# A change to a kernel

A Trainium2 kernel in Tile. Each change is traced through the code before it is run; then its result is given, and at the end why.

## The inputs

The reference program's inputs, by name, type and shape:

~~~text
L0_attn_x: float32 [4, 512, 1024]
L0_attn_w_qkv: float32 [1536, 1024]
L0_attn_b_qkv: float32 [1536]
L0_attn_w_o: float32 [1024, 1024]
L0_attn_b_o: float32 [1024]
L0_ffn_gate_w: float32 [8, 1024]
L0_ffn_base_w: float32 [1024, 1024]
L0_ffn_base_b: float32 [1024]
L0_ffn_lora_A: float32 [8, 16, 1024]
L0_ffn_lora_B: float32 [8, 1024, 16]
~~~

## The kernel

This version passes the check below. Parts that the changes do not touch are left out, as marked.

~~~python
import heapq
import math
from contextlib import ExitStack
from functools import partial
import concourse.bass as bass
import concourse.tile as tile
from concourse import mybir
from concourse.masks import make_causal_mask, make_identity
from concourse._compat import with_exitstack
F32 = mybir.dt.float32
AF = mybir.ActivationFunctionType
ALU = mybir.AluOpType
AX = mybir.AxisListType
P = 128
HEADS, KV_HEADS, HD = 32, 8, 32
GROUP = HEADS // KV_HEADS
E, R = 8, 16
LORA_SCALE = 2.0
EPS = 1e-5
MASKED = -1e30
QUADS = P // HD
SIGNAL = 0.1
FILL = 0.3
TILING = 0.4
PAIRED = 0.55
SAFE = 0.6
class Task:
    def __init__(self, at=None):
        self.at, self.then = at, []
    def finish(self, at):
        self.at = at
        then, self.then = self.then, []
        for f in then:
            f()
class Slots:
    def __init__(self, n):
        self.free, self.queue = [0.0] * n, []
    def take(self):
        task = Task()
        if self.free and not self.queue:
            task.finish(heapq.heappop(self.free))
        else:
            self.queue.append(task)
        return task
    def give(self, at):
        if self.queue:
            self.queue.pop(0).finish(at)
        else:
            heapq.heappush(self.free, at)
class Op:
    def __init__(self, urgent, **on):
        self.urgent, self.on = urgent, on
        self.ready = self.seq = self.resume = None
class Step:
    def __init__(self, us, issue, needs=(), bank=False, soon=()):
        self.us, self.issue, self.needs = us, issue, list(needs) + list(soon)
        self.tiled = False
        self.bank, self.soon = bank, soon
        self.done = Task()
class Order:
    ENGINES = ("dve", "act", "pool", "sp")
    def __init__(self, banks):
        self.now = self.at = 0.0
        self.free = dict.fromkeys(self.ENGINES, 0.0)
        self.waiting = {e: [] for e in self.ENGINES}
        self.seq = 0
        self.banks = banks
    def start(self, chain, at=0.0):
        task = Task()
        self._go_on(chain, task, at)
        return task
    def _go_on(self, chain, task, at):
        outer, self.at = self.at, at
        self._goes_on(chain, task, at)
        self.at = outer
    def _goes_on(self, chain, task, at):
# ... lines 77 to 85 left out
        elif isinstance(what, float):
            self._go_on(chain, task, at + what)
        else:
            tasks = [what] if isinstance(what, Task) else what
            left = [t for t in tasks if t.at is None]
            if not left:
# ... lines 92 to 94 left out
            def one_more():
                count[0] -= 1
                if not count[0]:
                    self._go_on(chain, task, max([at] + [t.at for t in tasks]))
# ... lines 99 to 120 left out
    def run(self, until):
        while True:
            what = self._next()
            if what is None or what[0] > until:
                return
            start, e, op = what
            for other in op.on:
                self.waiting[other].remove(op)
            us, issue = op.on[e]
            issue()
            self.free[e] = start + us
            op.resume(start + us + SIGNAL)
    def _ready(self, step):
        at = 0.0
        for t in step.needs:
            if t.at is None:
                return None
            at = max(at, t.at)
        if step.bank:
            if not self.banks.free:
                return None
            at = max(at, self.banks.free[0])
        return at
    def _take(self, step):
        if step.bank:
            heapq.heappop(self.banks.free)
        step.issue()
    def _is_ready(self, step):
        at = self._ready(step)
        return at is not None and at <= self.now
    def _comes(self, step):
        return all(t.at is not None for t in step.needs if t not in step.soon)
    def _choice(self, scores, values, lanes):
        later, ready, last = [], [], []
        score = scores[0] if scores else None
        value = values[0] if values and values[0].tiled else None
        waiting = []
        if score is not None and value is not None:
# ... lines 159 to 162 left out
        for lane in lanes:
# ... lines 164 to 167 left out
            if at <= self.now:
                if any(lane is w for w in waiting):
                    last.append(lane)
                elif at + SAFE <= self.now:
                    return lane, None
                else:
                    ready.append(lane)
        if ready or last:
# ... lines 176 to 220 left out
):
    nc = tc.nc
    NT, D = x.shape
    S = rope.shape[0]
    NQ = S // P
    ND = D // P
    NH = D // 512
    T = NT // P
    QKV = w_qkv.shape[1]
    KVD = KV_HEADS * HD
    NKT = KVD // P
    GL = E + E * R
    PSUM = bass.MemoryType.PSUM
    QSCALE = 1.0 / math.sqrt(HD)
    BANKS, SOFT, RING = 4, 8, 16
    const = ctx.enter_context(tc.tile_pool(name="const", bufs=1))
    xpool = ctx.enter_context(tc.tile_pool(name="xpool", bufs=1))
    acts = ctx.enter_context(tc.tile_pool(name="acts", bufs=2))
    ropes = ctx.enter_context(tc.tile_pool(name="ropes", bufs=1))
    qpool = ctx.enter_context(tc.tile_pool(name="qpool", bufs=8))
    kvpool = ctx.enter_context(tc.tile_pool(name="kvpool", bufs=3))
    soft = ctx.enter_context(tc.tile_pool(name="soft", bufs=SOFT))
    weights = ctx.enter_context(tc.tile_pool(name="weights", bufs=RING))
    small = ctx.enter_context(tc.tile_pool(name="small", bufs=2))
    ps_sc = ctx.enter_context(tc.tile_pool(name="ps_sc", bufs=1, space=PSUM))
    ps = ctx.enter_context(tc.tile_pool(name="ps", bufs=BANKS, space=PSUM))
    dram = ctx.enter_context(tc.tile_pool(name="dram", bufs=1, space=bass.MemoryType.DRAM))
# ... lines 248 to 253 left out
    order = Order(banks)
    start = order.start
    def dve(us, urgent, issue):
        return Op(urgent, dve=(us, issue))
    def act(us, urgent, issue):
        return Op(urgent, act=(us, issue))
    def pool(us, urgent, issue):
        return Op(urgent, pool=(us, issue))
    def sp(us, issue, urgent=0):
        return Op(urgent, sp=(us, issue))
    def copy(n, out, in_):
        return Op(
            0,
            act=(0.15 + n * 0.00085, lambda: nc.scalar.copy(out(), in_())),
            dve=(0.15 + n * 0.00105, lambda: nc.vector.tensor_copy(out(), in_())),
        )
    def combine(urgent, out, in0, in1, op, engines=("dve", "pool")):
        def issue(engine):
            engine.tensor_tensor(out=out(), in0=in0(), in1=in1(), op=op)
        on = {"dve": (0.68, partial(issue, nc.vector)), "pool": (1.3, partial(issue, nc.gpsimd))}
        return Op(urgent, **{e: on[e] for e in engines})
    ident = const.tile([P, P], F32, name="ident")
    make_identity(nc, ident)
    cmask = const.tile([P, P], F32, name="cmask")
    make_causal_mask(nc, cmask, MASKED)
    earlier = const.tile([P, E, E], F32, name="earlier")
    nc.gpsimd.memset(earlier, 1.0)
    nc.gpsimd.affine_select(
        out=earlier,
        in_=earlier,
        compare_op=ALU.is_gt,
        fill=0.0,
        base=0,
        pattern=[[1, E], [-1, E]],
        channel_multiplier=0,
    )
    neg_half = const.tile([P, 1], F32, name="neg_half")
    nc.gpsimd.memset(neg_half, -0.5)
    wkv_sb = const.tile([P, ND, 2 * KVD], F32, name="wkv_sb")
    rope_sb = const.tile([P, NQ, 2, HD], F32, name="rope_sb")
    bqkv_sb = const.tile([P, QKV], F32, name="bqkv_sb")
    bo_sb = const.tile([P, D], F32, name="bo_sb")
    wgl_sb = const.tile([P, ND, GL], F32, name="wgl_sb")
    wlora_sb = const.tile([P, D], F32, name="wlora_sb")
    bbase_sb = const.tile([P, D], F32, name="bbase_sb")
    LANDS = 2.0
    RATE = 370.0
    loaded = {}
    def load(name, kb, out, in_):
        loaded[name] = Task()
        return name, kb, out, in_
    def loads(what):
        def lands(name):
            yield LANDS
            loaded[name].finish(order.at)
        for name, kb, out, in_ in what:
            yield sp(kb / RATE, lambda: nc.sync.dma_start(out=out, in_=in_))
            start(lands(name), order.at)
    plain = {"q": w_qkv, "o": w_o, "f": w_base}
    mixed = {name: dram.tile([D, D], F32, name=f"mixed_{name}") for name in plain}
    has_mixed = {(name, c): Task() for name in plain for c in range(ND // 2)}
    biases = {
        "q": bqkv_sb,
        "o": bo_sb,
        "f": bbase_sb,
    }
    bias_steps = {name: const.tile([P, 512], F32, name=f"bias_step_{name}") for name in plain}
    has_bias = {name: Task() for name in plain}
    def mix(chunks):
        lo, hi = slice(0, 512), slice(512, D)
        for name, c in [(name, c) for name in plain for c in chunks]:
            w = plain[name]
            a_rows, b_rows = (slice((k + c) * P, (k + c + 1) * P) for k in (0, ND // 2))
            pair = []
            for rows in (a_rows, b_rows):
                yield w_slots.take()
                def bring():
                    pair.append(
                        xpool.tile([P, D], F32, tag="wide", bufs=4, name=f"mix_{name}_{c}")
                    )
                    nc.sync.dma_start(out=pair[-1], in_=w[rows, :D])
                yield sp(P * D * 4 / 1024 / RATE, bring, 1)
            yield LANDS
            a, b = pair
            for out, in0, in1 in (
                (a[:, lo], a[:, hi], a[:, lo]),
                (a[:, hi], b[:, hi], a[:, hi]),
                (b[:, hi], b[:, hi], a[:, lo]),
                (b[:, lo], b[:, lo], b[:, hi]),
            ):
                yield combine(4, lambda: out, lambda: in0, lambda: in1, ALU.subtract)
            for rows, t in ((a_rows, a), (b_rows, b)):
                yield sp(
                    P * D * 4 / 1024 / RATE,
                    lambda: nc.sync.dma_start(out=mixed[name][rows, :], in_=t),
                    1,
                )
            yield LANDS
            has_mixed[name, c].finish(order.at)
            for _ in pair:
                w_slots.give(order.at)
    def bias_step(name):
        yield loaded["b", name]
        b = biases[name]
        yield combine(
            4, lambda: bias_steps[name], lambda: b[:, 512:D], lambda: b[:, :512], ALU.subtract
        )
        has_bias[name].finish(order.at)
    class Piece:
        def __init__(self, in_, after, uses):
            self.in_, self.after, self.left, self.here = in_, after, uses, Task()
        def used(self, done):
            yield done
            self.left -= 1
            if not self.left:
                piece_slots.give(order.at)
    pieces = []
    def block(name, of, h, k, uses=1):
        new = []
        for c in range(ND // 2):
            at = (h * ND // 2 + c) * P
            after = has_mixed[name, c] if of is mixed else Task(0.0)
            new.append(Piece(of[name][at : at + P, k * 512 : (k + 1) * 512], after, uses))
        pieces.extend(new)
        return new
    def bring_pieces():
        def lands(piece):
            yield LANDS
            piece.here.finish(order.at)
        for k, piece in enumerate(pieces):
            yield piece.after
            yield piece_slots.take()
            def issue():
                piece.sb = weights.tile([P, 512], F32, tag="piece", name=f"piece_{k}")
                nc.sync.dma_start(out=piece.sb, in_=piece.in_)
            yield sp(P * 512 * 4 / 1024 / RATE, issue)
            start(lands(piece), order.at)
    class Norm:
        def __init__(self, name, urgent):
            self.name, self.urgent = name, urgent
            self.stats = None
        def half(self, src, h):
            if self.stats is None:
                self.stats = small.tile(
                    [P, NH, 6], F32, tag="stats", bufs=4, name=f"stats_{self.name}"
                )
            cols = slice(h * 512, (h + 1) * 512)
            yield dve(
                0.69,
                self.urgent,
                lambda: nc.vector.bn_stats(out=self.stats[:, h, :], in_=src()[:, cols]),
            )
        def scale(self):
            name = self.name
            def aggr():
                self.mv = small.tile([P, 2], F32, tag="mv", bufs=4, name=f"mv_{name}")
                nc.vector.bn_aggr(out=self.mv, in_=self.stats)
            def eps():
                self.veps = small.tile([P, 1], F32, tag="veps", bufs=4, name=f"veps_{name}")
                nc.vector.tensor_scalar_add(self.veps, self.mv[:, 1:2], EPS)
            def root():
                self.rstd = small.tile([P, 1], F32, tag="rstd", bufs=4, name=f"rstd_{name}")
                nc.gpsimd.tensor_tensor(out=self.rstd, in0=self.veps, in1=neg_half, op=ALU.pow)
# ... lines 417 to 419 left out
        def apply(self, dst, src, h):
            cols = slice(h * 512, (h + 1) * 512)
            yield dve(
                0.7,
                self.urgent,
                lambda: nc.vector.tensor_scalar(
# ... lines 426 to 428 left out
                    self.rstd,
                    ALU.subtract,
                    ALU.mult,
                ),
            )
    def add_half(y, z, h, urgent, either=False):
        cols = slice(h * 512, (h + 1) * 512)
        engines = ("dve", "pool") if either else ("pool",)
        yield combine(
            urgent, lambda: y()[:, cols], lambda: y()[:, cols], lambda: z()[:, cols], ALU.add, engines
        )
    def transposes(dst, src, halves, name, slot):
        steps, ready = [], []
        for h in range(NH):
            ready.append(Task())
            def issue(h=h):
                pt = ps.tile([P, 4, P], F32, tag="ps", name=f"pt_{name}_{h}")
                for c in range(4):
                    at = (4 * h + c) * P
                    nc.tensor.transpose(pt[:, c, :], src()[:, at : at + P], ident)
                def end():
                    yield step.done
                    yield copy(512, lambda: dst()[:, 4 * h : 4 * h + 4, :], lambda: pt)
                    banks.give(order.at)
                    ready[h].finish(order.at)
                step = steps_of[h]
                start(end(), order.now)
# ... lines 456 to 458 left out
    def project(lhsT, w, n, name, needs, take):
        acc = []
        steps = []
        def issue(c):
            if not acc:
                acc.append(ps.tile([P, 512], F32, tag="ps", name=f"acc_{name}"))
            last = c == len(needs) - 1
            nc.tensor.matmul(
                acc[0][:, :n], lhsT=lhsT(c), rhs=w(c), start=(c == 0), stop=last
            )
            if last:
                start(take(acc[0], steps_of[c].done), order.now)
        for c in range(len(needs)):
            us = 0.858 if n == 512 else 0.24
            steps.append(Step(us, partial(issue, c), needs[c], bank=(c == 0)))
        steps_of = list(steps)
        return steps
    def with_pieces(used, steps):
        for piece, step in zip(used, steps):
            start(piece.used(step.done))
        return steps
    def whole(name, tok_name, k, lhsT, ready, take, room, used=None, more=None):
        used = used or block(name, plain, 0, k) + block(name, plain, 1, k)
        needs = [[ready[c // 4], used[c].here] for c in range(ND)]
        needs[0] += room
        if more:
            needs.append(more[2])
        return with_pieces(
            used,
            project(
                lambda c: lhsT()[:, c, :] if c < ND else more[0](),
                lambda c: used[c].sb if c < ND else more[1],
                512,
                f"{name}_{tok_name}_{k}",
# ... lines 493 to 497 left out
    def seven(name, pair_name, tiles, ready, out, room, ended, free, more=None):
        a, b = tiles
        H = ND // 2
# ... lines 501 to 503 left out
        def part(k):
            return lambda: s[k]
        before = parts_taken[-1]
        parts_taken.append(Task())
        def parts(taken):
            yield before
            for k, in0, in1, op, wants in (
                (1, of_b[0], of_b[1], ALU.add, ready[1]),
                (2, part(1), of_a[0], ALU.subtract, ready[0][:1]),
                (3, of_a[0], of_b[0], ALU.subtract, []),
                (4, of_a[1], part(2), ALU.subtract, ready[0][1:]),
            ):
                yield wants
                yield part_slots.take()
                s[k] = acts.tile([P, H, P], F32, tag="part", bufs=4, name=f"s{k}_{name}_{pair_name}")
                yield combine(2, part(k), in0, in1, op)
                has_s[k].finish(order.at)
            taken.finish(order.at)
# ... lines 522 to 525 left out
        blocks = (
            (of_a[0], ready[0][0], plain, 0, 0),
            (part(2), has_s[2], mixed, 1, 1),
            (of_a[1], ready[0][1], plain, 1, 0),
            (part(1), has_s[1], mixed, 0, 0),
            (part(4), has_s[4], plain, 1, 1),
            (part(3), has_s[3], mixed, 0, 1),
            (of_b[1], ready[1][1], mixed, 1, 0),
# ... lines 534 to 545 left out
        def take(k, acc, when):
            in1, to, then = ends[k]
            yield when
            if k in releases:
                part_slots.give(order.at)
            if k == 2:
                free(0, order.at)
            if k == 6:
                free(1, order.at)
            if k:
                yield done[k - 1]
            if k == 0 or k == 3:
                yield has_bias[name]
            yield dve(0.69, 0, lambda: nc.vector.tensor_add(to(), acc, in1()))
            banks.give(order.at)
            if then is not None:
                into, what = then
                yield combine(1, into, into, what, ALU.add)
            done[k].finish(order.at)
            if k in finished:
                start(ended(*finished[k]), order.at)
        steps = []
        for k, (lhs, wants, of, h, half) in enumerate(blocks):
            used = block(name, of, h, half)
            needs = [[wants, piece.here] for piece in used]
            if not k:
                needs[0] += room
            extra = more[k] if more and k in more else None
            if extra:
                needs.append(extra[2])
            def lhsT(c, lhs=lhs, extra=extra):
                return lhs()[:, c, :] if c < H else extra[0]()
            def w(c, used=used, extra=extra):
                return used[c].sb if c < H else extra[1]
            steps += with_pieces(
                used,
# ... lines 582 to 584 left out
    def rotate(raw, n, i, name):
        nh, half = n // HD, HD // 2
        yield turn_slots.take()
        turn = ropes.tile([P, 512], F32, tag="turn", name=f"turn_{name}")
        raw3, turn3 = (a[:, :n].rearrange("p (h d) -> p h d", d=HD) for a in (raw, turn))
        for a, b in ((0, half), (half, 0)):
            sin = rope_sb[:, i, 1, a : a + half].unsqueeze(1).to_broadcast([P, nh, half])
            yield dve(
                0.1 + n * 0.00065,
                2,
                lambda: nc.vector.tensor_tensor(
                    out=turn3[:, :, a : a + half],
                    in0=raw3[:, :, b : b + half],
                    in1=sin,
                    op=ALU.mult,
# ... lines 600 to 613 left out
    def new_raw(name):
        return ropes.tile([P, 512], F32, tag="raw", bufs=6, name=f"raw_{name}")
    class Sequence:
        def __init__(self, b):
            self.kT = [None] * NKT
            self.kT_taken = [kT_slots.take() for _ in range(NKT)]
            self.has_k, self.v, self.has_v = {}, {}, {}
            self.b = b
            self.left = [NQ * GROUP] * NKT
            self.left_v = NQ * ND
        def k_tile(self, kt):
            if self.kT[kt] is None:
                self.kT[kt] = kvpool.tile([P, S], F32, tag="kT", name=f"kT_{self.b}_{kt}")
            return self.kT[kt]
    class Tokens:
        def __init__(self, t):
            self.t, self.i = t, t % NQ
            self.qT, self.has_q = {}, [Task() for _ in range(NH)]
            self.has_y, self.h_half = Task(), [Task() for _ in range(NH)]
            self.aT, self.has_aT = None, [Task() for _ in range(ND)]
            self.aT_taken, self.hT_taken, self.w_taken = Task(), Task(), Task()
            self.low_done = Task()
            self.q_left = [GROUP] * NH
            self.seq = None
    class Job:
        def __init__(self, tok, name, has_k=True, has_q=True):
            self.tok, self.name, self.has_k, self.has_q = tok, name, has_k, has_q
            self.issued, self.in_x = Task(), [Task() for _ in range(NH)]
            self.xn = self.tile = None
            self.left = has_k + has_q
        def xnT(self):
            if self.tile is None:
                self.tile = acts.tile([P, ND, P], F32, tag="xnT", name=f"T_xn_{self.name}")
            return self.tile
        def read(self, at):
            self.left -= 1
            if not self.left:
                xnT_slots.give(at)
    tokens = [Tokens(t) for t in range(T)]
    first = T - NQ
    line = tokens[:first] + tokens[first + 1 :] + [tokens[first]]
# ... lines 655 to 657 left out
    for n, tok in enumerate(line):
        tok.before = line[n - 1] if n else None
        tok.last = n == T - 1
    pairs = [line[n : n + 2] for n in range(0, T, 2)]
    def load_x(job):
        yield xa_slots.take()
        if job is not jobs[0]:
            yield has_wk
        rows = slice(job.tok.t * P, (job.tok.t + 1) * P)
        job.xn = xpool.tile([P, D], F32, tag="xa", bufs=1, name=f"xa_{job.name}")
        def lands(h):
            yield LANDS
            job.in_x[h].finish(order.at)
# ... lines 671 to 678 left out
    def load_y(tok):
        yield y_slots.take()
        yield has_rest
        def issue():
            tok.y = xpool.tile([P, D], F32, tag="y", bufs=2, name=f"y_{tok.t}")
            nc.sync.dma_start(out=tok.y, in_=x[tok.t * P : (tok.t + 1) * P, :])
        yield sp(P * D * 4 / 1024 / RATE, issue)
        yield LANDS
        tok.has_y.finish(order.at)
    def normed_x(job):
        norm = Norm(f"1_{job.name}", 3)
        halves = [Task() for _ in range(NH)]
        def normed():
            for h in range(NH):
                yield job.in_x[h]
                yield from norm.half(lambda: job.xn, h)
            yield from norm.scale()
            for h in range(NH):
                yield from norm.apply(lambda: job.xn, lambda: job.xn, h)
                halves[h].finish(order.at)
        start(normed())
        taken = Task()
        def take_slot():
            yield halves[0]
            yield xnT_slots.take()
            taken.finish(order.at)
        start(take_slot())
        turns, job.ready = transposes(job.xnT, lambda: job.xn, halves, f"xn_{job.name}", taken)
        def free_x():
            yield [s.done for s in turns]
            xa_slots.give(order.at)
        start(free_x())
        return turns
    def keys_values(job):
        tok, seq = job.tok, job.tok.seq
        t, i = tok.t, tok.i
        raw, has_raw, k_ready = [], Task(), Task()
        def take_raw():
            yield [job.ready[0]] + seq.kT_taken
            yield v_slots.take()
            yield raw_slots.take()
            has_raw.finish(order.at)
        start(take_raw())
        def take(acc, done):
            yield done
            job.read(order.at)
            def v_issue():
                seq.v[i] = kvpool.tile([P, KVD], F32, tag="v", bufs=6, name=f"v_{t}")
                nc.vector.tensor_add(
                    seq.v[i], acc[:, KVD : 2 * KVD], bqkv_sb[:, D + KVD : D + 2 * KVD]
                )
            yield dve(0.41, 0, v_issue)
            seq.has_v[i].finish(order.at)
            raw.append(new_raw(f"k_{t}"))
            yield dve(
                0.1 + KVD * 0.00115,
                0,
                lambda: nc.vector.tensor_add(
                    raw[0][:, :KVD], acc[:, :KVD], bqkv_sb[:, D : D + KVD]
                ),
            )
            banks.give(order.at)
            yield from rotate(raw[0], KVD, i, f"k_{t}")
            k_ready.finish(order.at)
        def turn_k():
            pt = ps.tile([P, 4, P], F32, tag="ps", name=f"pt_k_{t}")
            for kt in range(NKT):
                nc.tensor.transpose(pt[:, kt, :], raw[0][:, kt * P : (kt + 1) * P], ident)
            def end():
                yield step_k.done
                raw_slots.give(order.at)
                for kt in range(NKT):
                    yield copy(
                        P,
                        lambda: seq.k_tile(kt)[:, i * P : (i + 1) * P],
                        lambda: pt[:, kt, :],
                    )
                banks.give(order.at)
                seq.has_k[i].finish(order.at)
            start(end(), order.now)
        step_k = Step(0.23, turn_k, [k_ready], bank=True)
        needs = [[job.ready[c // 4], loaded["kv", c]] for c in range(ND)]
        needs[0] += [has_raw, loaded["b", "q"]]
        products = project(
# ... lines 763 to 765 left out
    def queries(pair, used=None):
        raw, q_ready, steps_q = {}, {}, {}
        def take_room():
            yield q_job[pair[0]].ready[0]
            for _ in range(NH * len(pair)):
                yield qT_slots.take()
                yield raw_slots.take()
            has_room.finish(order.at)
        has_room = Task()
        start(take_room())
        def out(k, h):
            if (k, h) not in raw:
                raw[k, h] = new_raw(f"q_{pair[k].t}_{h}")
            return raw[k, h]
        def ended(k, h):
            yield from rotate(raw[k, h], 512, pair[k].i, f"q_{pair[k].t}_{h}")
            q_ready[k, h].finish(order.at)
        def turn_q(k, h):
            tok = pair[k]
            pt = ps.tile([P, 4, P], F32, tag="ps", name=f"pt_q_{tok.t}_{h}")
            for c in range(4):
                nc.tensor.transpose(pt[:, c, :], raw[k, h][:, c * P : (c + 1) * P], ident)
            def end():
                yield steps_q[k, h].done
                raw_slots.give(order.at)
                tok.qT[h] = qpool.tile([P, 4, P], F32, tag="qT", name=f"qT_{tok.t}_{h}")
                yield act(
                    0.6, 0, lambda: nc.scalar.activation(tok.qT[h], pt, AF.Copy, scale=QSCALE)
                )
                banks.give(order.at)
                tok.has_q[h].finish(order.at)
            start(end(), order.now)
        for k, h in [(0, 0), (0, 1), (1, 0), (1, 1)][: NH * len(pair)]:
            q_ready[k, h] = Task()
            steps_q[k, h] = Step(0.44, partial(turn_q, k, h), [q_ready[k, h]], bank=True)
        names = [q_job[tok] for tok in pair]
        if len(pair) == 2:
            steps = seven(
                "q",
                f"{pair[0].t}",
                [job.xnT for job in names],
                [job.ready for job in names],
                out,
                [has_room],
                ended,
                lambda k, at: names[k].read(at),
            )
            return [[steps_q[0, 0], steps_q[0, 1]], [steps_q[1, 1]], [steps_q[1, 0]]], steps
        def take(h, acc, done):
            yield done
            if h == NH - 1:
                names[0].read(order.at)
            cols = slice(h * 512, (h + 1) * 512)
            yield dve(0.69, 0, lambda: nc.vector.tensor_add(out(0, h), acc, bqkv_sb[:, cols]))
            banks.give(order.at)
            yield from ended(0, h)
        steps = []
        for h in range(NH):
            steps += whole(
                "q",
                pair[0].t,
                h,
                names[0].xnT,
                names[0].ready,
                partial(take, h),
                [has_room],
                used and used[h],
            )
        return [[steps_q[0, 0], steps_q[0, 1]]], steps
    def attended(tok):
        t = tok.t
        norms = Norm(f"2_{t}", 2), Norm(f"3_{t}", 2)
        halves = [Task() for _ in range(NH)]
        summed = [Task() for _ in range(NH)]
        def take_slot():
            if tok.before is not None:
                yield tok.before.w_taken
            yield [tok.aT_taken, all_mixed]
            yield w_slots.take()
            tok.w_taken.finish(order.at)
        start(take_slot())
        def w():
            if not hasattr(tok, "w"):
                tok.w = xpool.tile([P, D], F32, tag="wide", bufs=4, name=f"w_{t}")
            return tok.w
        tok.w_tile = w
        def ended(h):
            yield from norms[0].half(w, h)
            halves[h].finish(order.at)
        def sum_half(h):
            yield from norms[0].apply(w, w, h)
            yield from add_half(lambda: tok.y, w, h, 1, tok.last)
            yield from norms[1].half(lambda: tok.y, h)
            summed[h].finish(order.at)
        def rest():
            yield halves
            yield tok.has_y
            yield from norms[0].scale()
            for h in range(NH):
                start(sum_half(h), order.at)
            yield summed
            yield from norms[1].scale()
            for h in range(NH):
                yield from norms[1].apply(w, lambda: tok.y, h)
                tok.h_half[h].finish(order.at)
        start(rest())
        return ended
    def attention_out(pair):
        ended = [attended(tok) for tok in pair]
        ready = [[tok.has_aT[ND - 1], tok.has_aT[ND - 1]] for tok in pair]
        def out(k, h):
            return pair[k].w_tile()[:, h * 512 : (h + 1) * 512]
        def free(k, at):
            aT_slots.give(at)
        tiles = [lambda tok=tok: tok.aT for tok in pair]
        if len(pair) == 2:
            return seven(
                "o",
                f"{pair[0].t}",
                tiles,
                ready,
                out,
                [pair[1].w_taken],
                lambda k, h: ended[k](h),
                free,
            )
        def take(h, acc, done):
            yield done
            if h == NH - 1:
                free(0, order.at)
            cols = slice(h * 512, (h + 1) * 512)
            yield dve(0.69, 0, lambda: nc.vector.tensor_add(out(0, h), acc, bo_sb[:, cols]))
            banks.give(order.at)
            yield from ended[0](h)
        steps = []
        for h in range(NH):
            steps += whole(
                "o", pair[0].t, h, tiles[0], ready[0], partial(take, h), [pair[0].w_taken]
            )
        return steps
    def gate(t, logits_ps, w):
        lg = small.tile([P, E], F32, tag="lg", name=f"lg_{t}")
        yield dve(0.16, 2, lambda: nc.vector.tensor_copy(lg, logits_ps))
        nmax = small.tile([P, 1], F32, tag="gmax", name=f"gmax_{t}")
        yield dve(0.16, 2, lambda: nc.vector.tensor_reduce(nmax, lg, AX.X, ALU.max, negate=True))
        own = lg.unsqueeze(2).to_broadcast([P, E, E])
        other = lg.unsqueeze(1).to_broadcast([P, E, E])
        ex = small.tile([P, E], F32, tag="ex", name=f"ex_{t}")
        def exps():
            yield act(0.3, 1, lambda: nc.scalar.activation(ex, lg, AF.Exp, bias=nmax))
        has_ex = start(exps(), order.at)
        above = small.tile([P, E, E], F32, tag="above", bufs=1, name=f"above_{t}")
        tied = small.tile([P, E, E], F32, tag="tied", bufs=1, name=f"tied_{t}")
        rank = small.tile([P, E], F32, tag="rank", name=f"rank_{t}")
        for us, issue in (
            (0.3, lambda: nc.vector.tensor_tensor(out=above, in0=other, in1=own, op=ALU.is_gt)),
            (0.3, lambda: nc.vector.tensor_tensor(out=tied, in0=other, in1=own, op=ALU.is_equal)),
            (0.3, lambda: nc.vector.tensor_tensor(out=tied, in0=tied, in1=earlier, op=ALU.mult)),
            (0.3, lambda: nc.vector.tensor_tensor(out=above, in0=above, in1=tied, op=ALU.add)),
            (0.22, lambda: nc.vector.tensor_reduce(rank, above, AX.X, ALU.add)),
        ):
            yield dve(us, 2, issue)
        yield has_ex
        total = small.tile([P, 1], F32, tag="gtot", name=f"gtot_{t}")
        yield dve(
            0.25,
            2,
            lambda: nc.vector.scalar_tensor_tensor(
                w, rank, 2.0, ex, ALU.is_lt, ALU.mult, accum_out=total
            ),
        )
        yield dve(0.16, 2, lambda: nc.vector.reciprocal(total, total))
        yield dve(
            0.23,
            2,
            lambda: nc.vector.tensor_scalar(w, w, total, LORA_SCALE, ALU.mult, ALU.mult),
        )
    def gated(tok):
        t = tok.t
        def hT():
            if not hasattr(tok, "hT"):
                tok.hT = acts.tile([P, ND, P], F32, tag="hT", name=f"T_h_{t}")
            return tok.hT
        tok.hT_tile = hT
        def take_slot():
            yield tok.h_half[0]
            if tok.before is not None:
                yield tok.before.hT_taken
            yield hT_slots.take()
            tok.hT_taken.finish(order.at)
        start(take_slot())
        turns, tok.h_ready = transposes(hT, lambda: tok.w, tok.h_half, f"h_{t}", tok.hT_taken)
        low_in = Task()
        def take_gl(gl, done):
            yield done
            w = small.tile([P, E], F32, tag="w", name=f"w_{t}")
            yield from gate(t, gl[:, :E], w)
            tok.low = small.tile([P, E, R], F32, tag="low", bufs=1, name=f"low_{t}")
            yield dve(
                0.29,
                2,
                lambda: nc.vector.tensor_tensor(
                    out=tok.low,
                    in0=gl[:, E:GL].rearrange("p (e r) -> p e r", r=R),
                    in1=w.unsqueeze(2).to_broadcast([P, E, R]),
                    op=ALU.mult,
                ),
            )
            banks.give(order.at)
            low_in.finish(order.at)
        def turn_low():
            pt = ps.tile([P, 4, P], F32, tag="ps", name=f"pt_low_{t}")
            nc.tensor.transpose(pt[:, 0, :], tok.low.rearrange("p e r -> p (e r)"), ident)
            def end():
                yield step_low.done
                tok.lowT = small.tile([P, P], F32, tag="lowT", name=f"lowT_{t}")
                yield copy(P, lambda: tok.lowT, lambda: pt[:, 0, :])
                banks.give(order.at)
                tok.low_done.finish(order.at)
            start(end(), order.now)
        step_low = Step(0.11, turn_low, [low_in], bank=True)
        gl = project(
            lambda c: hT()[:, c, :],
            lambda c: wgl_sb[:, c, :],
            GL,
            f"gl_{t}",
            [[tok.h_ready[c // 4], loaded["gl"]] for c in range(ND)],
            take_gl,
        )
        return turns, [step_low], gl
    def finished(tok):
        t = tok.t
        norm = Norm(f"4_{t}", 3)
        halves = [Task() for _ in range(NH)]
        added, out_halves = [Task() for _ in range(NH)], [Task() for _ in range(NH)]
        def ended(h):
            yield from norm.half(lambda: tok.w, h)
            halves[h].finish(order.at)
        def out_half(h):
            yield from norm.apply(lambda: tok.w, lambda: tok.w, h)
            yield from add_half(lambda: tok.y, lambda: tok.w, h, 2, tok.last)
            added[h].finish(order.at)
            cols = slice(h * 512, (h + 1) * 512)
            yield sp(
                0.7,
                lambda: nc.sync.dma_start(
                    out=out[t * P : (t + 1) * P, cols], in_=tok.y[:, cols]
                ),
            )
            yield LANDS
            out_halves[h].finish(order.at)
        def rest():
            yield halves
            yield from norm.scale()
            for h in range(NH):
                start(out_half(h), order.at)
            yield added
            w_slots.give(order.at)
            yield out_halves
            y_slots.give(order.at)
        start(rest())
        return ended
    def ffn(pair):
        ended = [finished(tok) for tok in pair]
        def to(k, h):
            return pair[k].w[:, h * 512 : (h + 1) * 512]
        def free(k, at):
            hT_slots.give(at)
        def lowT(k):
            return lambda: pair[k].lowT
        lo, hi = wlora_sb[:, :512], wlora_sb[:, 512:D]
        if len(pair) == 2:
            a, b = pair
            d, has_d = [], Task()
            def difference():
                yield [a.low_done, b.low_done]
                d.append(small.tile([P, P], F32, tag="lowTd", bufs=1, name=f"lowTd_{a.t}"))
                yield dve(0.2, 1, lambda: nc.vector.tensor_sub(d[0], a.lowT, b.lowT))
                has_d.finish(order.at)
# ... lines 1045 to 1063 left out
        tok = pair[0]
        def take(h, acc, done):
            yield done
            if h == NH - 1:
                free(0, order.at)
            cols = slice(h * 512, (h + 1) * 512)
            yield dve(0.69, 0, lambda: nc.vector.tensor_add(to(0, h), acc, bbase_sb[:, cols]))
            banks.give(order.at)
            yield from ended[0](h)
# ... lines 1073 to 1085 left out
    class Group:
        def __init__(self, tok, at, n):
            self.tok, self.seq, self.at, self.n = tok, tok.seq, at, n
            self.kt = at // GROUP
            self.name = f"{tok.t}_{at}"
            self.parts = 2 if self.tok in line[-2:] else 1
            self.exps, self.normed = [Task() for _ in range(QUADS)], [Task() for _ in range(QUADS)]
            self.pr, self.prT = [None] * QUADS, [None] * QUADS
            self.has_prT = [Task() for _ in range(QUADS)]
    def scores(g):
        tok, seq = g.tok, g.seq
        i, n = tok.i, (tok.i + 1) * P
        sc = ps_sc.tile([P, QUADS, 512], F32, tag="sc", name=f"sc_{g.name}")
# ... lines 1099 to 1109 left out
        nmax = small.tile([P, QUADS, GROUP], F32, tag="nmax", bufs=3, name=f"nmax_{g.name}")
        total = small.tile([P, QUADS, GROUP], F32, tag="total", bufs=3, name=f"total_{g.name}")
        rtot = small.tile([P, QUADS, GROUP], F32, tag="rtot", bufs=3, name=f"rtot_{g.name}")
        def quadrant(r):
            urgent = 1 + r / QUADS
            yield soft_slots.take()
            pr = soft.tile([P, GROUP, P], F32, tag="soft", name=f"pr_{g.name}_{r}")
# ... lines 1117 to 1152 left out
                kT_slots.give(order.at)
            q = QUADS // g.parts
            for r0 in range(0, QUADS, q):
                some = slice(r0, r0 + q)
                diag = sc4[:, some, :, i * P : n]
                yield dve(
                    0.15 + q * g.n * 0.135,
                    1,
                    lambda: nc.vector.tensor_tensor(
                        out=diag,
                        in0=diag,
                        in1=cmask.unsqueeze(1).unsqueeze(1).to_broadcast([P, q, g.n, P]),
                        op=ALU.add,
                    ),
                )
                yield dve(
                    0.15 + q * g.n * n * 0.00105,
                    1,
                    lambda: nc.vector.tensor_reduce(
                        nmax[:, some, : g.n], sc4[:, some], AX.X, ALU.max, negate=True
                    ),
                )
                for r in range(r0, r0 + q):
                    start(quadrant(r), order.at)
        start(softmax(), order.now)
    def turn(g, r):
        m = g.n * (g.tok.i + 1)
        pt = ps.tile([P, 4, P], F32, tag="ps", name=f"pt_p_{g.name}_{r}")
        for j in range(m):
            nc.tensor.transpose(pt[:, j, :], g.pr[r][:, j * P : (j + 1) * P], ident)
        def end():
            yield g.turned[r].done
            soft_slots.give(order.at)
            yield soft_slots.take()
            prT = g.prT[r] = soft.tile([P, NQ, P], F32, tag="soft", name=f"prT_{g.name}_{r}")
            yield copy(m * P, lambda: prT[:, :m, :], lambda: pt[:, :m, :])
            banks.give(order.at)
            g.has_prT[r].finish(order.at)
        start(end(), order.now)
    def values(g):
        tok, i = g.tok, g.tok.i
        if tok.aT is None:
            tok.aT = acts.tile([P, ND, P], F32, tag="aT", bufs=3, name=f"aT_{tok.t}")
        av = ps.tile([P, GROUP, P], F32, tag="ps", name=f"av_{g.name}")
        for c in range(g.n):
            for j in range(i + 1):
                for r in range(QUADS):
                    head = g.kt * GROUP + r
                    nc.tensor.matmul(
                        av[r * HD : (r + 1) * HD, c, :],
                        lhsT=g.seq.v[j][:, head * HD : (head + 1) * HD],
                        rhs=g.prT[r][:, c * (i + 1) + j, :],
                        start=(j == 0),
                        stop=(j == i),
                    )
        def end():
            yield g.valued.done
            for r in range(QUADS):
                soft_slots.give(order.at)
            yield copy(
                g.n * P, lambda: tok.aT[:, g.at : g.at + g.n, :], lambda: av[:, : g.n, :]
            )
            banks.give(order.at)
            for c in range(g.n):
                tok.has_aT[g.at + c].finish(order.at)
            g.seq.left_v -= g.n
            if not g.seq.left_v:
                for _ in range(NQ):
                    v_slots.give(order.at)
        start(end(), order.now)
    has_wk, has_rest, all_mixed = Task(), Task(), Task()
    def all_loads():
        wkv = [
            load(
                ("kv", c),
                P * 2 * KVD * 4 / 1024,
                wkv_sb[:, c, :],
                w_qkv[c * P : (c + 1) * P, D : D + 2 * KVD],
            )
            for c in range(ND)
        ]
        rotary = load("rope", 128, rope_sb, rope.rearrange("(i p) a d -> p i a d", p=P))
        bias_q = load(("b", "q"), 768, bqkv_sb, b_qkv.broadcast_to([P, QKV]))
        rest = [
            load(("b", "o"), 512, bo_sb, b_o.broadcast_to([P, D])),
            load("gl", 544, wgl_sb, w_gl.rearrange("(c p) e -> p c e", p=P)),
            load("lora", 512, wlora_sb, w_lora),
            load(("b", "f"), 512, bbase_sb, b_base.broadcast_to([P, D])),
        ]
        def chain():
            yield jobs[0].issued
            yield from loads(wkv)
            start(bring_pieces(), order.at)
            yield from loads([bias_q, rotary])
            has_wk.finish(order.at)
            yield jobs[1].issued
            mixes = [start(mix(range(k, ND // 2, 2)), order.at) for k in range(2)]
            yield from loads(rest)
            has_rest.finish(order.at)
            yield mixes
            all_mixed.finish(order.at)
        start(chain())
        for name in plain:
            start(bias_step(name))
    all_loads()
    sequences = [Sequence(b) for b in range(T // NQ)]
    for tok in tokens:
        tok.seq = sequences[tok.t // NQ]
        tok.seq.has_k[tok.i], tok.seq.has_v[tok.i] = Task(), Task()
    for job in jobs:
        start(load_x(job))
    for tok in line:
        start(load_y(tok))
        def take_aT(tok):
            if tok.before is not None:
                yield tok.before.aT_taken
            yield tok.has_q
            yield aT_slots.take()
            tok.aT_taken.finish(order.at)
        start(take_aT(tok))
    score_lane, value_lane, turn_lanes = [], [], []
    groups = []
    for tok in line:
        n = min(GROUP, NQ // (tok.i + 1))
        groups += [Group(tok, at, n) for at in range(0, ND, n)]
    *groups, g0, g1 = groups
    groups.append(g1)
    groups.insert(len(groups) - 2, g0)
    for k, g in enumerate(groups):
        tok = g.tok
        blocks = g.n * (tok.i + 1)
        needs = [tok.has_q[g.kt]] + [tok.seq.has_k[i] for i in range(tok.i + 1)]
        soon = groups[k - 1].exps if k else []
        if k > 1:
            needs += [s.done for s in groups[k - 2].turned]
        g.scored = Step(0.218 * blocks, partial(scores, g), needs, soon=soon)
        g.turned = [
            Step(0.109 * blocks, partial(turn, g, r), [g.normed[r]], bank=True)
            for r in range(QUADS)
        ]
        needs = [tok.seq.has_v[i] for i in range(tok.i + 1)] + [tok.aT_taken]
        g.valued = Step(0.218 * blocks, partial(values, g), needs, bank=True, soon=g.has_prT)
        g.scored.tiled = g.valued.tiled = True
        score_lane.append(g.scored)
        value_lane += g.turned + [g.valued]
    kv_lane, gl_lane, main_lane = [], [], []
    for job in jobs:
        turn_lanes.append(normed_x(job))
        if job.has_k:
            turns, products = keys_values(job)
            turn_lanes.append(turns)
            kv_lane += products
    def q_of(pair, used=None):
        turns, products = queries(pair, used)
        turn_lanes.extend(turns)
        main_lane.extend(products)
    def out_of(pair):
        main_lane.extend(attention_out(pair))
    def ffn_of(pair):
        for tok in pair:
            turns, turn_low, products = gated(tok)
            turn_lanes.extend([turns, turn_low])
            gl_lane.extend(products)
        main_lane.extend(ffn(pair))
    used = [block("q", plain, 0, k, 2) + block("q", plain, 1, k, 2) for k in range(NH)]
    for tok in pairs[0]:
        q_of([tok], used)
    q_of(pairs[1])
    for n, pair in enumerate(pairs[:-1]):
        out_of(pair)
        if n + 2 < len(pairs):
            q_of(pairs[n + 2])
        ffn_of(pair)
    for tok in pairs[-1]:
        out_of([tok])
    for tok in pairs[-1]:
        ffn_of([tok])
    order.tensor(score_lane, turn_lanes, value_lane, [gl_lane, kv_lane, main_lane])
def _arrays(inputs):
# ... lines 1332 to 1334 left out
    b, s, d = x.shape
    half = HD // 2
    paired = np.concatenate([np.arange(half) * 2, np.arange(half) * 2 + 1])
    per = P // HD
    heads = np.array(
# ... lines 1340 to 1349 left out
    order = np.concatenate([q_cols, k_cols, v_cols])
# ... lines 1351 to 1373 left out
def kernel(**inputs):
# ... lines 1375 to 1380 left out
    for name, a in laid.items():
        arrays[f"in_{name}_dram"] = a
        args.append(
            nc.dram_tensor(
# ... lines 1385 to 1387 left out
    args.append(
        nc.dram_tensor(
# ... lines 1390 to 1397 left out
~~~

## The check

Each version is built for the chip and then run in the instruction-level simulator with its race detector on. The run must end, and the outputs must be finite and agree with the reference within bounds. A version can fail by a data race, a semaphore race, a deadlock, NaN or inf, wrong values, a read of memory that it has not written, or a refusal by the build. The simulator fills memory that was never written with NaN and refuses most reads of bytes that still belong to an earlier tile. Tile gives a tile its slot at its first write; tiles of one tag take their slots in the order in which the code first writes them, while other ready work may be reordered; a deadlock over slots is found when the kernel is built. The race detector takes semaphore waits and drains, with what follows from them, as order. Queue order serves between TensorE's matmuls and transposes, except in the row-tile case below; on another engine it does not order a compute instruction's write after an earlier compute instruction's read, whatever the distance. It also counts as data races, when nothing orders them, two engines on one PSUM bank and 32-partition quadrant, reads included; two matmuls from different row tiles of one tiling mode into one bank and quadrant; and two Pool instructions in which different Q7 cores both read or both write the same 16 partitions, the cores being counted from each operand's start partition. A wait on an engine's compute instruction covers its earlier compute instructions. Most reads of SBUF or PSUM bytes last written under another tensor's name are refused, padding included.

## Change 1, to the kernel above

~~~diff
--- before.py
+++ after.py
@@ -321,7 +321,7 @@
     has_bias = {name: Task() for name in plain}
     def mix(chunks):
         lo, hi = slice(0, 512), slice(512, D)
-        for name, c in [(name, c) for name in plain for c in chunks]:
+        for name, c in chunks:
             w = plain[name]
             a_rows, b_rows = (slice((k + c) * P, (k + c + 1) * P) for k in (0, ND // 2))
             pair = []
@@ -341,7 +341,7 @@
                 (b[:, hi], b[:, hi], a[:, lo]),
                 (b[:, lo], b[:, lo], b[:, hi]),
             ):
-                yield combine(4, lambda: out, lambda: in0, lambda: in1, ALU.subtract)
+                yield combine(2, lambda: out, lambda: in0, lambda: in1, ALU.subtract)
             for rows, t in ((a_rows, a), (b_rows, b)):
                 yield sp(
                     P * D * 4 / 1024 / RATE,
@@ -840,7 +840,7 @@
         def take_slot():
             if tok.before is not None:
                 yield tok.before.w_taken
-            yield [tok.aT_taken, all_mixed]
+            yield [tok.aT_taken, has_w if tok in pairs[0] else all_mixed]
             yield w_slots.take()
             tok.w_taken.finish(order.at)
         start(take_slot())
@@ -914,8 +914,8 @@
         def exps():
             yield act(0.3, 1, lambda: nc.scalar.activation(ex, lg, AF.Exp, bias=nmax))
         has_ex = start(exps(), order.at)
-        above = small.tile([P, E, E], F32, tag="above", bufs=1, name=f"above_{t}")
-        tied = small.tile([P, E, E], F32, tag="tied", bufs=1, name=f"tied_{t}")
+        above = small.tile([P, E, E], F32, tag="above", name=f"above_{t}")
+        tied = small.tile([P, E, E], F32, tag="tied", name=f"tied_{t}")
         rank = small.tile([P, E], F32, tag="rank", name=f"rank_{t}")
         for us, issue in (
             (0.3, lambda: nc.vector.tensor_tensor(out=above, in0=other, in1=own, op=ALU.is_gt)),
@@ -960,7 +960,7 @@
             yield done
             w = small.tile([P, E], F32, tag="w", name=f"w_{t}")
             yield from gate(t, gl[:, :E], w)
-            tok.low = small.tile([P, E, R], F32, tag="low", bufs=1, name=f"low_{t}")
+            tok.low = small.tile([P, E, R], F32, tag="low", name=f"low_{t}")
             yield dve(
                 0.29,
                 2,
@@ -1220,7 +1220,7 @@
                 for _ in range(NQ):
                     v_slots.give(order.at)
         start(end(), order.now)
-    has_wk, has_rest, all_mixed = Task(), Task(), Task()
+    has_wk, has_rest, has_w, all_mixed = Task(), Task(), Task(), Task()
     def all_loads():
         wkv = [
             load(
@@ -1246,10 +1246,16 @@
             yield from loads([bias_q, rotary])
             has_wk.finish(order.at)
             yield jobs[1].issued
-            mixes = [start(mix(range(k, ND // 2, 2)), order.at) for k in range(2)]
+            half = ND // 4
+            mixes = [
+                start(mix([(name, k + 2 * c) for name in ("q", "o") for c in range(half)]), order.at)
+                for k in range(2)
+            ]
             yield from loads(rest)
             has_rest.finish(order.at)
             yield mixes
+            has_w.finish(order.at)
+            yield start(mix([("f", c) for c in range(2 * half)]), order.at)
             all_mixed.finish(order.at)
         start(chain())
         for name in plain:
~~~

### Trace

1. The hunks, in order.
- Hunk 1: `mix` iterates over `(name, c)` pairs handed in. It touches `w_slots`, tag `wide` (`bufs=4`, [128, D] fp32), `mixed[name]` in DRAM and `has_mixed`.
- Hunk 2: the `urgent` value of the four subtractions goes from 4 to 2. It alters the emission order on VectorE and GpSimd.
- Hunk 3: `take_slot` of `attended` waits on `has_w` instead of `all_mixed` for tokens of `pairs[0]`, before `w_slots.take()`.
- Hunk 4: tags `above` and `tied` lose `bufs=1` and take the pool's `bufs=2`.
- Hunk 5: tag `low` likewise.
- Hunk 6: new task `has_w`.
- Hunk 7: two chains mix `q` and `o`, `has_w` finishes, then one chain mixes `f`, then `all_mixed` finishes.

2. Shapes. `mix` pairs `a[:, lo]` (512 columns) with `a[:, hi]` = `slice(512, D)`, so D = 1024, ND = 8, NH = 2, `half = ND // 4` = 2. `has_mixed` holds c = 0..3 for each of q, o, f.

3. Is every chunk still mixed exactly once? Chain k = 0 runs (q,0), (q,2), (o,0), (o,2). Chain k = 1 runs (q,1), (q,3), (o,1), (o,3). The third chain runs `range(2 * half)` = (f,0)..(f,3). For c = 0 the rows are `(0+0)*128` = 0:128 and `(4+0)*128` = 512:640. For c = 3 they are 384:512 and 896:1024. All twelve `has_mixed` tasks finish, and all 1024 rows of each `mixed` tensor are written.

4. Who writes `mixed["f"]` before it is read? A piece of it has `after = has_mixed[name, c]`, and `bring_pieces` does `yield piece.after` before emitting its DMA. `block` reads rows `(h*4 + c)*128`, which are `a_rows` for h = 0 and `b_rows` for h = 1 of the same c. `has_mixed[name, c].finish` follows both stores, so the load is traced after the store. Since `mixed` is a tile of the `dram` pool, Tile puts the wait on the store's completion.

5. Demand on `wide`. The line that creates `w_slots` is left out (248 to 253). The passing code runs two chains that each hold two slots at once, against a tag of `bufs=4`; a count of 4 fits both facts. After `has_w`, the holders are the f chain (2 per chunk) and `tok.w` of `line[0]` and `line[1]` (1 each). The other tokens wait on `all_mixed`. The peak is 2 + 2 = 4.

6. Can the f chain starve? At `has_w.finish`, both chains have given back all slots, since `w_slots.give` precedes the end of `mix`. Worst case, both tokens of `pairs[0]` take one at once and 2 remain. The f chain takes 2, mixes, gives 2, and repeats for c = 0, 1, 2, 3. No third token competes, because `line[2]` sits on `all_mixed`. The chain depends on no piece, bank or TensorE step, only on `sp` and `combine` ops. It ends, and `all_mixed` finishes.

7. Does the release of `pairs[0]`'s slots wait on f? `w_slots.give` in `finished.rest` follows `ffn(pairs[0])`, whose `seven` needs `mixed["f"]` pieces. That edge runs from f to the tokens, and step 6 shows no edge back, so no cycle forms. With a count below 4 the cycle would exist, but only at an unseen constant.

8. Does the physical tag agree with the virtual count? `tok.w` is created in `w()` after `w_taken`: `attention_out` puts `pair[1].w_taken` (or `pair[0].w_taken`) in `room` of the first step, and `pair[1]` waits on `tok.before.w_taken`. A mix tile is written in `bring` after its `w_slots.take()`. A mix tile's last accessor is its store DMA, emitted before the give. A `tok.w`'s last accessor is `add_half`, emitted before `yield added`. So at each first write in program order at most 3 other `wide` tiles still have accessors to come. One possible order is w_0, f0a, f0b, w_1, f1a, f1b. There f1a needs f0a or f0b released, and both wait only on earlier-traced subtractions and stores. Allocation in write order finds a slot each time.

9. Pieces ring. The order of `pieces` is unchanged: q for `pairs[0]` (plain), q of `pairs[1]`, o of `pairs[0]`, q of `pairs[2]`, f of `pairs[0]`. `bring_pieces` may stall at a mixed f piece until its chunk lands. The earlier pieces it holds are freed by steps that need at most `w_taken` of `pairs[0]`, which now arrives sooner. The o pieces of `pairs[1]` come after the f pieces, and the steps that free them need `all_mixed`, which step 6 delivers.

10. Urgency 2. The chain yields each `combine` and resumes only after `issue()`, so the four subtractions keep their order: `a lo`, `a hi`, `b hi` (reads the new `a lo`), `b lo` (reads the new `b hi`). The lambdas over `out`, `in0`, `in1` are evaluated before the loop advances. Values are the same. Operands are SBUF fp32 from partition 0, legal on both engines. Their neighbours on GpSimd now include `add_half` and the `pow` of `root`. These touch other tiles, except for the read-only `neg_half`, read by `root` alone among them, with all operands starting at partition 0, so each Q7 core keeps its own 16 partitions.

11. Does the new timing overfill tags that have no `Slots` guard? `gate` uses `lg`, `gmax`, `ex`, `rank`, `gtot`, `w` with 2 slots each. `above` and `tied` now also have 2, so two interleaved gates fit. With `bufs=1`, a second gate's write of `above` ahead of the first gate's `tensor_reduce` would not fit. Three gates at once need three `hT` tiles; tag `hT` has 2 slots, and `line[2]` cannot reach `gated` until `hT_slots.give` in the ffn of `pairs[0]`, whose extra matmul needs `low_done`. `low` is read by `turn_low` alone, and 2 slots cover a pair. `lowTd` keeps `bufs=1`; its reader lies in left-out lines of `ffn`.

12. Space. `above` and `tied` are 8·8·4 = 256 B, and `low` is 8·16·4 = 512 B per partition. Growth is 1 KiB per partition. Rough total in KiB: const 16+~1+6+4+4.25+4+4+6+1.3 ≈ 47; xpool 16+4+8 = 28; acts 8+8+12+8 = 36; ropes 2+12 = 14; qpool 16; kvpool 6+6 = 12; soft 16; weights 32; small about 5. The sum is about 206, with S = 512 inferred from `prT` sharing tag `soft`. That is near the roughly 208 KiB usable that the Trainium skill gives in "SBUF — State Buffer". In bytes: const 16384+1024+6144+4096+4352+4096+4096+6144+512+512+256+32 = 47648; xpool 28672; acts 36864; ropes 14336; qpool 16384; kvpool 12288; soft 16384; weights 32768; subtotal 205344. The pool `small` after the change holds about 5200 (`above` 512, `tied` 512, `low` 1024, `lowT` 1024, `lowTd` 512, short tiles about 1600 with padding). The total is about 210500 against about 212800, a margin of about 2.2 KiB.

13. Weighing. The scheduler's `_next`, `_choice` and `tensor` are partly left out, so the exact emission order cannot be run by hand. No printed line yields a certain fault. The riskiest new access is the overlap of f's mix tiles with `pairs[0]`'s `tok.w` in tag `wide`. It is closed by `yield [tok.aT_taken, has_w if tok in pairs[0] else all_mixed]`, which caps demand at 4 = `bufs`. The remaining possibilities, in order, are an SBUF refusal from padding larger than estimated and a slot deadlock on an unguarded tag under the new order. The forecast is a pass.

Verdict before the run: it passes the check (chance of passing: 80 in 100).

### Result

The version passed the check.

## Why change 1 passed

A near version deadlocked:

~~~text
DeadlockException: Deadlock detected!
Tile above_1_2339 (needed by I-2344, InstTensorTensor from kernel.py::921) is waiting for a slot of tag 'above' of pool 'small' (bufs=1); all of that tag's slots are held by above_0_2298.
If the tiles on a line above must be live at the same time, raise bufs= for their tag or give some of them another tag.
  line 1399, in kernel: with _tile.TileContext(nc) as tc:
~~~

From that version to this one:

~~~diff
--- before.py
+++ after.py
@@ -915,6 +915,6 @@
             yield act(0.3, 1, lambda: nc.scalar.activation(ex, lg, AF.Exp, bias=nmax))
         has_ex = start(exps(), order.at)
-        above = small.tile([P, E, E], F32, tag="above", bufs=1, name=f"above_{t}")
-        tied = small.tile([P, E, E], F32, tag="tied", bufs=1, name=f"tied_{t}")
+        above = small.tile([P, E, E], F32, tag="above", name=f"above_{t}")
+        tied = small.tile([P, E, E], F32, tag="tied", name=f"tied_{t}")
         rank = small.tile([P, E], F32, tag="rank", name=f"rank_{t}")
         for us, issue in (
@@ -961,5 +961,5 @@
             w = small.tile([P, E], F32, tag="w", name=f"w_{t}")
             yield from gate(t, gl[:, :E], w)
-            tok.low = small.tile([P, E, R], F32, tag="low", bufs=1, name=f"low_{t}")
+            tok.low = small.tile([P, E, R], F32, tag="low", name=f"low_{t}")
             yield dve(
                 0.29,
~~~

The change lets the tokens of `pairs[0]` take their `wide` slots at `has_w`, and the message shows that the gates of tokens 0 and 1 overlap under the new order. No run separates that hunk from the new mix order and urgency as the source of the overlap. The weakest place is tag `above`, which has no `Slots` guard. Each `yield dve(us, 2, issue)` in `gate` hands control back to the scheduler, so a second gate can write its `above` before the first gate's `tensor_reduce(rank, above, ...)` is emitted.

In the near version, with `bufs=1`, `above_1_2339` (I-2344, an InstTensorTensor from line 921, the `is_gt` that first writes `above`) waits for the slot held by `above_0_2298`. That slot is released only after its last reader, the `tensor_reduce` into `rank`; the message does not print what holds that reader back. The rule is in the message: tiles of one tag that are live together need as many slots. The build finds this deadlock, so no program results.

The line that keeps this version right is `above = small.tile([P, E, E], F32, tag="above", name=f"above_{t}")`, which takes the pool's `bufs=2`. `tied` lives inside the same span and gains the same cover, and `low` also gains a second slot. The three lines change together, so whether `tied` or `low` deadlocks alone is not run.

The original kernel passed with `bufs=1`. There every token waited on `all_mixed`, and that emission order likely kept the two gates apart; no printed line enforces it.

On a chip. No chip run of this version is shown, and a pass in the simulator leaves that open.

The trace in hindsight. Step 11 decided it: two interleaved gates need two slots of `above`, which the near version's message confirms. Step 10's list of neighbours on GpSimd is short: the `combine` calls in `seven` and `bias_step` can also be issued there.

Steps 5 to 8 rested on the left-out count of `w_slots`, taken as 4. Step 11's bound on a third gate rested on the left-out `hT_slots` count and `ffn` lines. Step 12 rested on an inferred S = 512 and an estimated size of `small`; its subtotal 205344 recounts. Step 13 ranked `wide` as the riskiest place, while the only failure shown lies in `above`. The pass settles both open doubts for this build: space and slot deadlock.

To carry over. When a change moves a wait earlier in a kernel whose chains are interleaved by a scheduler, check every `bufs=1` tag without a slot guard: can two chains have a tile of that tag written and still unread at once?
